# Filler matmuls on the tensor engine during the drain steps of the layer pipeline

A Trainium2 kernel in raw Bass, reviewed for correctness before it was run.

## The reference

~~~python
import numpy as np
import jax
import jax.numpy as jnp
def _softmax(x, axis=-1):
    return jax.nn.softmax(x, axis=axis)
def _gelu(x):
    return jax.nn.gelu(x, approximate=True)
def _silu(x):
    return jax.nn.silu(x)
def _sigmoid(x):
    return jax.nn.sigmoid(x)
def _layernorm(x, axis=-1, eps=1e-05):
    m = jnp.mean(x, axis=axis, keepdims=True)
    v = jnp.var(x, axis=axis, keepdims=True)
    return (x - m) / jnp.sqrt(v + eps)
def _scatter_add(tgt, idx, src, axis=0):
    return tgt.at[idx].add(src)
def _segment_sum(src, seg, n):
    return jax.ops.segment_sum(src, seg, n)
kernel_name = 'mk_sandwich_d1_jaxref_r8_123417'
def setup_inputs(seed: int=0):
    np.random.seed(seed)
    _w = jnp.asarray
    def _L0_attn_setup():
        import jax, jax.numpy as jnp
        import numpy as np
        EPS = 1e-08
        def rms_norm_multihead(x, weight):
            x32 = x.astype(jnp.float32)
            normed = x32 * jax.lax.rsqrt(jnp.mean(x32 * x32, axis=-1, keepdims=True) + EPS)
            return normed.astype(x.dtype) * weight
        key = jax.random.key(seed)
        k0, k1, k2 = jax.random.split(key, 3)
        B, L, D, H = (2, 128, 128, 16)
        d = D // H
        X = jax.random.normal(k0, (B, L, D), dtype=jnp.float32)
        Wq = jax.random.normal(k1, (D, D), dtype=jnp.float32) * 0.02
        Wv = jax.random.normal(k2, (D, D), dtype=jnp.float32) * 0.02
        q_norm_w = jnp.ones((H, d), dtype=jnp.float32)
        v_norm_w = jnp.ones((H, d), dtype=jnp.float32)
        return {'X': X, 'Wq': Wq, 'Wv': Wv, 'q_norm_w': q_norm_w, 'v_norm_w': v_norm_w}
    _L0_attn_in = _L0_attn_setup()
    def _L0_ffn_setup():
        import jax, jax.numpy as jnp
        import numpy as np
        DIM = 128
        DEPTH = 6
        HEADS = 16
        DIM_HEAD = 64
        WINDOW = 32
        INNER = HEADS * DIM_HEAD
        DIM_INNER = int(DIM * 4 * 2 / 3)
        QK_SCALE = 8.0
        def shift_tokens(t):
            a, s = jnp.split(t, 2, -1)
            s = jnp.pad(s, ((0, 0), (1, 0), (0, 0)))[:, :-1]
            return jnp.concatenate([a, s], -1)
        def l2norm(t):
            return t / jnp.maximum(jnp.linalg.norm(t, axis=-1, keepdims=True), 1e-12)
        def rotate_half(x):
            x1, x2 = jnp.split(x, 2, -1)
            return jnp.concatenate([-x2, x1], -1)
        def rotary_tables(n):
            half = jnp.arange(0, DIM_HEAD, 2, dtype=jnp.float32)
            inv_freq = 1.0 / 10000.0 ** (half / DIM_HEAD)
            t = jnp.arange(n, dtype=jnp.float32)
            freqs = t[:, None] * inv_freq[None, :]
            freqs = jnp.concatenate([freqs, freqs], -1)
            base_scale = (half + 0.4 * DIM_HEAD) / (1.4 * DIM_HEAD)
            power = (t - n // 2) / (WINDOW // 2)
            scale = base_scale[None, :] ** power[:, None]
            scale = jnp.concatenate([scale, scale], -1)
            return (freqs, scale)
        def local_attention(q, k, v):
            b, h, n, d = q.shape
            w = WINDOW
            nw = n // w
            bq = q.reshape(b, h, nw, w, d)
            bk = k.reshape(b, h, nw, w, d)
            bv = v.reshape(b, h, nw, w, d)
            def look(t):
                p = jnp.pad(t, ((0, 0), (0, 0), (1, 0), (0, 0), (0, 0)))
                return jnp.concatenate([p[:, :, :nw], p[:, :, 1:]], axis=3)
            bk2, bv2 = (look(bk), look(bv))
            seq = jnp.arange(n).reshape(nw, w)
            seq_p = jnp.pad(seq, ((1, 0), (0, 0)), constant_values=-1)
            jt = jnp.concatenate([seq_p[:nw], seq_p[1:]], axis=1)
            it = seq[:, :, None]
            jb = jt[:, None, :]
            mask = (it < jb) | (it > jb + w) | (jb == -1)
            sim = jnp.einsum('bhwie,bhwje->bhwij', bq, bk2) * QK_SCALE
            sim = jnp.where(mask, -jnp.finfo(sim.dtype).max, sim)
            attn = jax.nn.softmax(sim, -1)
            out = jnp.einsum('bhwij,bhwje->bhwie', attn, bv2)
            return out.reshape(b, h, n, d)
        def attn_layer(x, Wqkv, qs, ksc, Wo):
            b, n, _ = x.shape
            qkv = x @ Wqkv
            q, k, v = jnp.split(qkv, 3, -1)
            sh = lambda t: t.reshape(b, n, HEADS, DIM_HEAD).transpose(0, 2, 1, 3)
            q, k, v = (sh(q), sh(k), sh(v))
            q = l2norm(q) * qs
            k = l2norm(k) * ksc
            freqs, scale = rotary_tables(n)
            cos, sin = (jnp.cos(freqs), jnp.sin(freqs))
            q = q * cos * scale + rotate_half(q) * sin * scale
            inv = 1.0 / scale
            k = k * cos * inv + rotate_half(k) * sin * inv
            out = local_attention(q, k, v)
            out = out.transpose(0, 2, 1, 3).reshape(b, n, INNER)
            return out @ Wo
        def ffn_layer(x, g, bln, W1, b1, W2, b2):
            mu = x.mean(-1, keepdims=True)
            var = ((x - mu) ** 2).mean(-1, keepdims=True)
            xn = (x - mu) / jnp.sqrt(var + 1e-05) * g + bln
            hg = xn @ W1 + b1
            a, gate = jnp.split(hg, 2, -1)
            return a * jax.nn.gelu(gate, approximate=False) @ W2 + b2
        key = jax.random.key(seed)
        ks = jax.random.split(key, 8)
        B, N = (2, 256)
        init = lambda k, shape: jax.random.normal(k, shape, jnp.float32) * 0.02
        return {'x': jax.random.normal(ks[0], (B, N, DIM), jnp.float32), 'Wqkv': init(ks[1], (DEPTH, DIM, 3 * INNER)), 'q_scale': jnp.ones((DEPTH, DIM_HEAD), jnp.float32), 'k_scale': jnp.ones((DEPTH, DIM_HEAD), jnp.float32), 'Wo': init(ks[2], (DEPTH, INNER, DIM)), 'ln_g': jnp.ones((DEPTH, DIM), jnp.float32), 'ln_b': jnp.zeros((DEPTH, DIM), jnp.float32), 'W1': init(ks[3], (DEPTH, DIM, 2 * DIM_INNER)), 'b1': jnp.zeros((DEPTH, 2 * DIM_INNER), jnp.float32), 'W2': init(ks[4], (DEPTH, DIM_INNER, DIM)), 'b2': jnp.zeros((DEPTH, DIM), jnp.float32)}
    _L0_ffn_in = _L0_ffn_setup()
    _d = {'L0_attn_X': _L0_attn_in['X'], 'L0_attn_Wq': _L0_attn_in['Wq'], 'L0_attn_Wv': _L0_attn_in['Wv'], 'L0_attn_q_norm_w': _L0_attn_in['q_norm_w'], 'L0_attn_v_norm_w': _L0_attn_in['v_norm_w'], 'L0_ffn_Wqkv': _L0_ffn_in['Wqkv'], 'L0_ffn_q_scale': _L0_ffn_in['q_scale'], 'L0_ffn_k_scale': _L0_ffn_in['k_scale'], 'L0_ffn_Wo': _L0_ffn_in['Wo'], 'L0_ffn_ln_g': _L0_ffn_in['ln_g'], 'L0_ffn_ln_b': _L0_ffn_in['ln_b'], 'L0_ffn_W1': _L0_ffn_in['W1'], 'L0_ffn_b1': _L0_ffn_in['b1'], 'L0_ffn_W2': _L0_ffn_in['W2'], 'L0_ffn_b2': _L0_ffn_in['b2']}
    _x0 = _d['L0_attn_X']
    _d['L0_attn_X'] = jax.random.normal(jax.random.fold_in(jax.random.key(seed), 1), (2, 1024, 128), dtype=_x0.dtype)
    del _x0
    return _d
def reference(L0_attn_X, L0_attn_Wq, L0_attn_Wv, L0_attn_q_norm_w, L0_attn_v_norm_w, L0_ffn_Wqkv, L0_ffn_q_scale, L0_ffn_k_scale, L0_ffn_Wo, L0_ffn_ln_g, L0_ffn_ln_b, L0_ffn_W1, L0_ffn_b1, L0_ffn_W2, L0_ffn_b2):
    def _L0_attn_ref(X, Wq, Wv, q_norm_w, v_norm_w):
        import jax, jax.numpy as jnp
        import numpy as np
        EPS = 1e-08
        def rms_norm_multihead(x, weight):
            x32 = x.astype(jnp.float32)
            normed = x32 * jax.lax.rsqrt(jnp.mean(x32 * x32, axis=-1, keepdims=True) + EPS)
            return normed.astype(x.dtype) * weight
        B, L, D = X.shape
        H, d = q_norm_w.shape
        K = X.reshape(B, L, H, d)
        Q = rms_norm_multihead((X @ Wq.T).reshape(B, L, H, d), q_norm_w)
        V = rms_norm_multihead((X @ Wv.T).reshape(B, L, H, d), v_norm_w)
        W = jnp.cumsum(jnp.einsum('blhd,blhe->blhde', K, V), axis=1)
        out = jnp.einsum('blhd,blhde->blhe', Q, W).reshape(B, L, D)
        return out
    def _L0_ffn_ref(x, Wqkv, q_scale, k_scale, Wo, ln_g, ln_b, W1, b1, W2, b2):
        import jax, jax.numpy as jnp
        import numpy as np
        DIM = 128
        DEPTH = 6
        HEADS = 16
        DIM_HEAD = 64
        WINDOW = 32
        INNER = HEADS * DIM_HEAD
        DIM_INNER = int(DIM * 4 * 2 / 3)
        QK_SCALE = 8.0
        def shift_tokens(t):
            a, s = jnp.split(t, 2, -1)
            s = jnp.pad(s, ((0, 0), (1, 0), (0, 0)))[:, :-1]
            return jnp.concatenate([a, s], -1)
        def l2norm(t):
            return t / jnp.maximum(jnp.linalg.norm(t, axis=-1, keepdims=True), 1e-12)
        def rotate_half(x):
            x1, x2 = jnp.split(x, 2, -1)
            return jnp.concatenate([-x2, x1], -1)
        def rotary_tables(n):
            half = jnp.arange(0, DIM_HEAD, 2, dtype=jnp.float32)
            inv_freq = 1.0 / 10000.0 ** (half / DIM_HEAD)
            t = jnp.arange(n, dtype=jnp.float32)
            freqs = t[:, None] * inv_freq[None, :]
            freqs = jnp.concatenate([freqs, freqs], -1)
            base_scale = (half + 0.4 * DIM_HEAD) / (1.4 * DIM_HEAD)
            power = (t - n // 2) / (WINDOW // 2)
            scale = base_scale[None, :] ** power[:, None]
            scale = jnp.concatenate([scale, scale], -1)
            return (freqs, scale)
        def local_attention(q, k, v):
            b, h, n, d = q.shape
            w = WINDOW
            nw = n // w
            bq = q.reshape(b, h, nw, w, d)
            bk = k.reshape(b, h, nw, w, d)
            bv = v.reshape(b, h, nw, w, d)
            def look(t):
                p = jnp.pad(t, ((0, 0), (0, 0), (1, 0), (0, 0), (0, 0)))
                return jnp.concatenate([p[:, :, :nw], p[:, :, 1:]], axis=3)
            bk2, bv2 = (look(bk), look(bv))
            seq = jnp.arange(n).reshape(nw, w)
            seq_p = jnp.pad(seq, ((1, 0), (0, 0)), constant_values=-1)
            jt = jnp.concatenate([seq_p[:nw], seq_p[1:]], axis=1)
            it = seq[:, :, None]
            jb = jt[:, None, :]
            mask = (it < jb) | (it > jb + w) | (jb == -1)
            sim = jnp.einsum('bhwie,bhwje->bhwij', bq, bk2) * QK_SCALE
            sim = jnp.where(mask, -jnp.finfo(sim.dtype).max, sim)
            attn = jax.nn.softmax(sim, -1)
            out = jnp.einsum('bhwij,bhwje->bhwie', attn, bv2)
            return out.reshape(b, h, n, d)
        def attn_layer(x, Wqkv, qs, ksc, Wo):
            b, n, _ = x.shape
            qkv = x @ Wqkv
            q, k, v = jnp.split(qkv, 3, -1)
            sh = lambda t: t.reshape(b, n, HEADS, DIM_HEAD).transpose(0, 2, 1, 3)
            q, k, v = (sh(q), sh(k), sh(v))
            q = l2norm(q) * qs
            k = l2norm(k) * ksc
            freqs, scale = rotary_tables(n)
            cos, sin = (jnp.cos(freqs), jnp.sin(freqs))
            q = q * cos * scale + rotate_half(q) * sin * scale
            inv = 1.0 / scale
            k = k * cos * inv + rotate_half(k) * sin * inv
            out = local_attention(q, k, v)
            out = out.transpose(0, 2, 1, 3).reshape(b, n, INNER)
            return out @ Wo
        def ffn_layer(x, g, bln, W1, b1, W2, b2):
            mu = x.mean(-1, keepdims=True)
            var = ((x - mu) ** 2).mean(-1, keepdims=True)
            xn = (x - mu) / jnp.sqrt(var + 1e-05) * g + bln
            hg = xn @ W1 + b1
            a, gate = jnp.split(hg, 2, -1)
            return a * jax.nn.gelu(gate, approximate=False) @ W2 + b2
        for i in range(DEPTH):
            x = attn_layer(shift_tokens(x), Wqkv[i], q_scale[i], k_scale[i], Wo[i]) + x
            x = ffn_layer(shift_tokens(x), ln_g[i], ln_b[i], W1[i], b1[i], W2[i], b2[i]) + x
        return x
    x = L0_attn_X
    x = x + _layernorm(_L0_attn_ref(_layernorm(x, axis=-1), L0_attn_Wq, L0_attn_Wv, L0_attn_q_norm_w, L0_attn_v_norm_w), axis=-1)
    x = x + _layernorm(_L0_ffn_ref(_layernorm(x, axis=-1), L0_ffn_Wqkv, L0_ffn_q_scale, L0_ffn_k_scale, L0_ffn_Wo, L0_ffn_ln_g, L0_ffn_ln_b, L0_ffn_W1, L0_ffn_b1, L0_ffn_W2, L0_ffn_b2), axis=-1)
    return x
_drawn_inputs = setup_inputs
def setup_inputs(seed=0):
    import zlib
    import numpy as np
    out = dict(_drawn_inputs(seed))
    spreads = {'L0_attn_q_norm_w': (1.0, 0.2),
     'L0_attn_v_norm_w': (1.0, 0.2),
     'L0_ffn_q_scale': (1.0, 0.6),
     'L0_ffn_k_scale': (1.0, 0.6),
     'L0_ffn_ln_g': (1.0, 0.6),
     'L0_ffn_ln_b': (0.0, 0.8),
     'L0_ffn_b1': (0.0, 0.8),
     'L0_ffn_b2': (0.0, 0.346)}
    factors = {'L0_ffn_W1': 4.488, 'L0_ffn_W2': 4.424}
    for name, (base, spread) in spreads.items():
        noise = np.random.default_rng([zlib.crc32(name.encode()), seed]).standard_normal(out[name].shape)
        drawn = base * np.exp(spread * noise) if base else spread * noise
        out[name] = jnp.asarray(drawn.astype(out[name].dtype))
    for name, factor in factors.items():
        out[name] = (out[name] * factor).astype(out[name].dtype)
    return out
~~~

## The kernel before

This version passed the check below.

Parts that the change does not touch are left out, as marked.

~~~python
from contextlib import ExitStack
import concourse.bass as bass
from concourse import mybir
ALU = mybir.AluOpType
ACT = mybir.ActivationFunctionType
AX = mybir.AxisListType
F32 = mybir.dt.float32
I32 = mybir.dt.int32
P = 128
LAYERS = 6
BATCH, SEQ = 2, 1024
BPB = SEQ // P
NB = BATCH * BPB
PARTS = 4
PB = NB // PARTS
STEPS = LAYERS * NB
PAIRS = STEPS // 2
PPL = NB // 2
PPB = BPB // 2
W2 = 2 * P
HEADS, DH = 16, 64
INNER = HEADS * DH
FT = INNER // P
WIN = 32
NW = P // WIN
FF = 341
FFT = [(0, 128), (128, 128), (256, FF - 256)]
LH, LD = 16, 8
LG = 4
LGH = LH // LG
SPREADS = 16 * 2 * (NW + 1)
MASKED = -4e37
SCORE_SCALE = 8.0
QK_ROOTS = 4 * HEADS
ROOTS = QK_ROOTS + 3
NEWTON = 3
ROOT_OPS = 3 + 3 * NEWTON
GUESS = float(0x5f3759df - 2 ** 22 - 2 ** 30)
def bcast(ap, axis, count):
    wide = ap.unsqueeze(axis)
    shape = list(wide.shape)
# ... lines 42 to 45 left out
def build(nc, x_in, wqv_in, lin_w_in, wqkv_in, scales_in, wo_in, w1_in, b1_in, w2_in, cols_in,
          square_in, head_in, head_cols_in, window_in, rope_in, out):
    with ExitStack() as ctx:
        def sb(name, shape, stack=ctx):
            return stack.enter_context(nc.sbuf_tensor(name, shape, F32))
        def sem(name, stack=ctx):
            return stack.enter_context(nc.semaphore(name))
# ... lines 53 to 63 left out
class Weights:
    def __init__(self, nc, ctx, wqkv_in, scales_in, wo_in, w1_in, b1_in, w2_in, cols_in, window_in, rope_in):
        def sb(name, shape):
            return ctx.enter_context(nc.sbuf_tensor(name, shape, F32))
        def sem(name):
            return ctx.enter_context(nc.semaphore(name))
# ... lines 70 to 103 left out
class Norm:
    def __init__(self, nc, ctx, tag, eps):
        self.eps = eps
        def sb(name, shape):
            return ctx.enter_context(nc.sbuf_tensor(f"{tag}_{name}", shape, F32))
        def sem(name):
            return ctx.enter_context(nc.semaphore(f"{tag}_{name}"))
# ... lines 111 to 139 left out
def linear_attention(nc, x_in, wqv_in, lin_w_in, square_in, head_in, head_cols_in, weights,
# ... lines 141 to 143 left out
    with ExitStack() as ctx:
        def sb(name, shape):
            return ctx.enter_context(nc.sbuf_tensor(name, shape, F32))
        def sem(name):
            return ctx.enter_context(nc.semaphore(name))
# ... lines 149 to 175 left out
        ps = ctx.enter_context(nc.psum_tensor("ps_lin", [P, 4096], F32))
# ... lines 177 to 202 left out
        def has_block(n):
            return not isinstance(n, int) or 0 <= n < NB
        def run(eng, step):
            for n in range(2):
# ... lines 207 to 233 left out
        def _(pe):
# ... lines 235 to 240 left out
            def project(q):
                pe.wait_ge(keysT_copied, q + 1)
                for n in range(PB):
                    last = pe.matmul(qv_place(q)[:, n * 2 * P:(n + 1) * 2 * P],
                                     xnT[:, (q * PB + n) * P:(q * PB + n + 1) * P], wqv[:, :],
                                     start=True, stop=True)
                last.then_inc(qv_done, 1)
            turn_keys(0)
# ... lines 249 to 259 left out
            def score(n, u):
                pe.wait_ge(k_staged, n + 1)
                pe.wait_ge(heads_cut, n + 1)
                for g in range(LG):
                    if not (isinstance(n, int) and n == 0):
                        pe.wait_ge(causal_cut, LG * (n - 1) + g + 1)
                    group = slice(g * (P // LG), (g + 1) * (P // LG))
                    pe.matmul(psa[:, g * 512:(g + 1) * 512], k_feat[group, u, :], q_heads[group, u, :, :],
                              start=True, stop=True).then_inc(scored, 1)
            def turn_back(n):
                pe.wait_ge(oT_copied, n + 1)
                if not (isinstance(n, int) and n == 0):
                    pe.wait_ge(out_copied, n)
                pe.matmul(ps_turn, oT[:, :], center_w[:, :], start=True, stop=True).then_inc(out_turned, 1)
            def outputs(n, u):
                pe.wait_ge(state_kept, n + 1)
                pe.wait_ge(v_cut, n + 1)
                pe.wait_ge(causal_cut, LG * (n + 1))
                if not (isinstance(n, int) and n == 0):
                    pe.wait_ge(oT_copied, n)
                pe.matmul(ps_out, state[:, :], qT[:, bass.ds(n * P, P)], start=True, stop=False,
                          skip_group_check=True)
                for h in range(LGH):
                    for g in range(LG):
                        rows = slice(g * (P // LG), (g + 1) * (P // LG))
                        last = pe.matmul(ps_out[rows, :], v_heads[:, u, g, h, :], scores[:, u, LGH * g + h, :],
                                         start=False, stop=(h == LGH - 1), skip_group_check=True)
                last.then_inc(out_done, 1)
                if not (isinstance(n, int) and n == 0):
                    pe.wait_ge(delta_cut, n)
                pe.matmul(ps_state, k_tok[:, u, :], v_tok[:, u, :], start=True, stop=True)\
                  .then_inc(state_done, 1)
            def step(n, u):
# ... lines 293 to 404 left out
        def _(dve):
# ... lines 406 to 426 left out
            dve.wait_ge(c_loaded, 48)
            dve.tensor_tensor(center_w[:, :], ident, mean_w, ALU.subtract).then_inc(center_set, 1)
            def cut_scores(n, u):
                for g in range(LG):
                    dve.wait_ge(scored, LG * n + g + 1)
                    if not (isinstance(n, int) and n < 2):
                        dve.wait_ge(out_done, n - 1)
                    dve.tensor_tensor(scores[:, u, LGH * g:LGH * (g + 1), :],
# ... lines 435 to 441 left out
            for b in range(BATCH):
                base = b * BPB
                dve.memset(state[:, :], 0.0).then_inc(state_kept, 1)
                def step(n, u):
# ... lines 446 to 448 left out
                    dve.tensor_tensor(delta[:, :], ps_state, head_blocks, ALU.mult).then_inc(delta_cut, 1)
                    if not (isinstance(n, int) and (n + 1) % BPB == 0):
                        dve.wait_ge(delta_cut, n + 1)
                        dve.wait_ge(state_kept, n + 1)
# ... lines 453 to 513 left out
def layers(nc, weights, xT, ident, mean_w, center_w, eps):
    with ExitStack() as ctx:
        def sb(name, shape):
            return ctx.enter_context(nc.sbuf_tensor(name, shape, F32))
        def sem(name):
            return ctx.enter_context(nc.semaphore(name))
        def psum(name):
            return ctx.enter_context(nc.psum_tensor(name, [P, 1024], F32))
# ... lines 522 to 541 left out
        pT = sb("pT", [P, 2, FT, P])
        attnT = sb("attnT", [P, FT, W2])
        mid = sb("mid", [P, BATCH * (SEQ + 1)])
        xs2 = sb("xs2", [P, W2])
        xc = sb("xc", [P, 3, W2])
        xcsq = sb("xcsq", [P, W2])
        xhat = sb("xhat", [P, W2])
        xn2 = sb("xn2", [P, W2])
        gate = sb("gate", [P, 3, W2])
        hid = sb("hid", [P, 3, W2])
        r0, r1, r2, pm = psum("r0"), psum("r1"), psum("r2"), psum("pm")
        pm_norm, pm_out = pm[:, 0:512], pm[:, 512:1024]
        minus_half, root_t = pm_out[:, 0:ROOTS], pm_out[:, ROOTS:2 * ROOTS]
        names = (
# ... lines 556 to 558 left out
            "center_done var_done rstd_spread up_done down_done "
            "staged1 qT_copied kT_copied k_carried q_squared k_squared v_copied exped pT_copied attnT_copied "
            "staged2 xc_squared xn2_ready gelued warmed warmed_exp "
            "cleared tabled q_turned k_turned q_summed k_summed refined "
# ... lines 563 to 565 left out
        S = {name: sem(name) for name in names}
# ... lines 567 to 569 left out
        LAG, FILLED, BEHIND = 2, 6, 4
        def runs(m):
            return not isinstance(m, int) or 0 <= m < PAIRS
        def first(n):
            return isinstance(n, int) and n == 0
        def run(eng, step):
            for m in range(FILLED):
                step(m)
            with eng.Fori(FILLED, PAIRS) as m:
                step(m)
            for m in range(PAIRS, PAIRS + BEHIND):
                step(m)
        def pair_at(m):
            return (m % PPL) * W2 + (m % PPL) // PPB
        @block.sync
        def _(sp):
# ... lines 586 to 588 left out
            def spread_v(n, u):
                turn = n + 1 if isinstance(n, int) else sp.snap(n + 1)
                sp.wait_ge(S["v_copied"], turn)
                sp.wait_ge(S["attended"], turn)
# ... lines 593 to 605 left out
            with sp.Fori(0, LAYERS - 1) as layer:
# ... lines 607 to 626 left out
                weights.load_w2(sp, following)
            with sp.Fori((STEPS - NB) // 2 + 3, STEPS // 2) as j:
                spread_v(2 * j, 0)
                spread_v(2 * j + 1, 1)
        @block.tensor
        def _(pe):
            def project(n, u, k, dst, done):
                pe.wait_ge(S["staged1"], n + 1)
                pe.wait_ge(S["wqkv_loaded"], 16 * (n // NB + 1))
                for c in range(2):
                    w = wqkv[:, bass.ds((n // NB) % 2, 1), k * INNER + c * 512:k * INNER + (c + 1) * 512]
                    pe.matmul(dst[:, c * 512:(c + 1) * 512], xs1[:, u, :], w.rearrange("p a n -> p (a n)"),
                              start=True, stop=True).then_inc(S[done], 1)
            def transpose_all(dst, src, done):
                for f in range(FT):
# ... lines 642 to 652 left out
            def score(n, u, dst):
# ... lines 654 to 658 left out
                for f in range(FT):
                    for s in range(2):
                        half = slice(DH * s, DH * (s + 1))
                        at = 512 * s + 2 * WIN * f
                        for w in range(NW):
                            rows = slice(WIN * w, WIN * (w + 1))
                            last = pe.matmul(dst[rows, at:at + 2 * WIN], qT[half, u, f, rows],
                                             kT[half, u, f, WIN * w:WIN * (w + 2)], start=True, stop=True)
                last.then_inc(S["scores_done"], 1)
            def attend(n, u, dst):
# ... lines 669 to 671 left out
                for i in range(FT // 2):
                    for w in range(NW):
                        for s in range(2):
                            for e in range(2):
# ... lines 676 to 678 left out
                                last = pe.matmul(dst[DH * s:DH * (s + 1), at + WIN * w:at + WIN * (w + 1)],
                                                 vwin[half, u, w, 2 * i + s, :],
                                                 pT[half, u, (FT // 2) * s + i, rows], start=True, stop=True)
                last.then_inc(S["attended"], 1)
            def out_project(m):
                pe.wait_ge(S["attnT_copied"], 2 * (m + 1))
                pe.wait_ge(S["wo_loaded"], 16 * (m // PPL + 1))
                for f in range(FT):
                    last = pe.matmul(pm_out[:, 0:W2], wo[:, f, :], attnT[:, (f % 2) * (FT // 2) + f // 2, :],
                                     start=(f == 0), stop=(f == FT - 1))
                last.then_inc(S["wo_done"], 1)
            def ff_center(m):
                pe.wait_ge(S["staged2"], m + 1)
                pe.matmul(pm_out[:, 0:W2], center_w[:, :], xs2[:, :], start=True, stop=True)\
                  .then_inc(S["center_done"], 1)
            def ff_var(m):
                pe.wait_ge(S["xc_squared"], m + 1)
                for u in range(2):
                    last = pe.matmul(pm_norm[:, u:u + 1], xcsq[:, u * P:(u + 1) * P], mean_w[:, 0:1],
                                     start=True, stop=True)
                last.then_inc(S["var_done"], 1)
            def spread_rstd(m):
                pe.wait_ge(S["refined"], ROOT_OPS * (m + LAG + 1))
                for u in range(2):
                    last = pe.matmul(pm_norm[:, u * P:(u + 1) * P],
                                     root[:, QK_ROOTS + u + 1:QK_ROOTS + u + 2].broadcast_to([P, P]), ident,
                                     start=True, stop=True)
                last.then_inc(S["rstd_spread"], 1)
            def ff_up(m, t, dst):
                if t == 0:
                    pe.wait_ge(S["xn2_ready"], m + 1)
                    pe.wait_ge(S["w1_loaded"], 16 * (m // PPL + 1))
                at, rows = FFT[t]
                for half in range(2):
                    last = pe.matmul(dst[0:rows, half * W2:(half + 1) * W2],
                                     w1[:, half * FF + at:half * FF + at + rows], xn2[:, :], start=True, stop=True)
                last.then_inc(S["up_done"], 1)
            def ff_down(m):
                pe.wait_ge(S["gated"], 3 * (m + 1))
                pe.wait_ge(S["w2_loaded"], 48 * (m // PPL + 1))
                for t, (at, rows) in enumerate(FFT):
                    last = pe.matmul(pm_norm[:, 0:W2], w2[0:rows, t, :], hid[0:rows, t, :], start=(t == 0),
                                     stop=(t == 2))
                last.then_inc(S["down_done"], 1)
            def step(m):
                if runs(m - 2):
                    if runs(m - 1):
                        pe.wait_ge(S["v_copied"], 2 * m)
                    elif runs(m - 1):
                        pe.wait_ge(S["q_turned"], 3 * (2 * m))
                    elif runs(m - 3):
                        pe.wait_ge(S["attnT_copied"], 2 * m - 4)
                    elif runs(m - 1):
                        pe.wait_ge(S["k_turned"], 3 * (2 * m - 1))
                    elif runs(m - 3):
                        pe.wait_ge(S["pT_copied"], 2 * m - 4)
                    else:
                        pe.wait_ge(S["v_copied"], 2 * m - 2)
                    turn_probs(2 * m - 3, 1, r1)
                if runs(m):
                    if runs(m - 1):
                        pe.wait_ge(S["k_turned"], 3 * (2 * m))
                    elif runs(m - 2):
                        pe.wait_ge(S["masked"], 2 * m - 2)
                    elif runs(m - 2):
                        pe.wait_ge(S["kT_copied"], 2 * m - 2)
                    elif runs(m - 2):
                        pe.wait_ge(S["qT_copied"], 2 * m - 2)
                    elif runs(m - 1):
                        pe.wait_ge(S["q_turned"], 3 * (2 * m - 1))
                    elif runs(m - 2):
                        pe.wait_ge(S["k_turned"], 3 * (2 * m - 2))
                    elif runs(m - 3):
                        pe.wait_ge(S["masked"], 2 * m - 4)
                    elif runs(m - 3):
                        pe.wait_ge(S["kT_copied"], 2 * m - 4)
                    elif runs(m - 3):
                        pe.wait_ge(S["qT_copied"], 2 * m - 4)
                    elif runs(m - 2):
                        pe.wait_ge(S["q_turned"], 3 * (2 * m - 3))
                    project(2 * m, 0, 0, r0, "q_proj")
                if runs(m - 4):
                    if runs(m - 5):
                        pe.wait_ge(S["x_ready"], PPL + m - 4)
                    elif runs(m - 3):
                        pe.wait_ge(S["refined"], ROOT_OPS * (m - 1) + 2)
                    else:
                        pe.wait_ge(S["hatted"], m - 3)
                    ff_up(m - 4, 0, pm_norm)
                if runs(m - 1):
                    if runs(m - 2):
                        pe.wait_ge(S["attnT_copied"], 2 * m - 3)
                    elif runs(m - 2):
                        pe.wait_ge(S["pT_copied"], 2 * m - 3)
                    else:
                        pe.wait_ge(S["v_copied"], 2 * m - 1)
                    turn_q(2 * m - 2, 0, r2)
                if runs(m):
                    if runs(m - 2):
                        pe.wait_ge(S["pT_copied"], 2 * m - 2)
                    elif runs(m - 1):
                        pe.wait_ge(S["v_copied"], 2 * m)
                    elif runs(m - 1):
                        pe.wait_ge(S["q_turned"], 3 * (2 * m))
                    elif runs(m - 3):
                        pe.wait_ge(S["attnT_copied"], 2 * m - 4)
                    elif runs(m - 1):
                        pe.wait_ge(S["k_turned"], 3 * (2 * m - 1))
                    elif runs(m - 3):
                        pe.wait_ge(S["pT_copied"], 2 * m - 4)
                    elif runs(m - 2):
                        pe.wait_ge(S["v_copied"], 2 * m - 2)
                    elif runs(m - 2):
                        pe.wait_ge(S["q_turned"], 3 * (2 * m - 2))
                    elif runs(m - 4):
                        pe.wait_ge(S["attnT_copied"], 2 * m - 6)
                    elif runs(m - 2):
                        pe.wait_ge(S["k_turned"], 3 * (2 * m - 3))
                    project(2 * m, 0, 1, r1, "k_proj")
                if runs(m - 1):
                    pe.wait_ge(S["qT_copied"], 2 * m - 1)
                    turn_k(2 * m - 2, 0, r2)
                if runs(m - 4):
                    if runs(m - 3):
                        pe.wait_ge(S["xc_squared"], m - 2)
                    elif runs(m - 3):
                        pe.wait_ge(S["residual1"], m - 2)
                    elif runs(m - 5):
                        pe.wait_ge(S["gated"], 3 * (m - 5) + 2)
                    else:
                        pe.wait_ge(S["xc_squared"], m - 3)
                    pe.wait_ge(S["refined"], ROOT_OPS * (min(m, PAIRS + LAG) if isinstance(m, int) else m))
                    ff_up(m - 4, 1, pm_out)
                if runs(m - 1):
                    if runs(m):
                        pe.wait_ge(S["q_turned"], 3 * (2 * m + 1))
                    else:
                        pe.wait_ge(S["k_turned"], 3 * (2 * m))
                    turn_q(2 * m - 1, 1, r0)
                if runs(m - 4):
                    pe.wait_ge(S["gated"], 3 * (m - 4) + 1)
                    ff_up(m - 4, 2, pm_norm)
                if runs(m - 1):
                    score(2 * m - 2, 0, r2)
                    pe.wait_ge(S["qT_copied"], 2 * m)
                    turn_k(2 * m - 1, 1, r0)
                if runs(m - 2):
                    if runs(m):
                        pe.wait_ge(S["k_turned"], 3 * (2 * m + 1))
                    attend(2 * m - 3, 1, r1)
                if runs(m - 1):
                    score(2 * m - 1, 1, r0)
                if runs(m):
                    if runs(m - 1):
                        pe.wait_ge(S["masked"], 2 * m - 1)
                    elif runs(m - 1):
                        pe.wait_ge(S["kT_copied"], 2 * m - 1)
                    elif runs(m - 1):
                        pe.wait_ge(S["qT_copied"], 2 * m - 1)
                    elif runs(m - 2):
                        pe.wait_ge(S["attnT_copied"], 2 * m - 3)
                    elif runs(m - 2):
                        pe.wait_ge(S["pT_copied"], 2 * m - 3)
                    elif runs(m - 1):
                        pe.wait_ge(S["v_copied"], 2 * m - 1)
                    elif runs(m - 2):
                        pe.wait_ge(S["masked"], 2 * m - 3)
                    elif runs(m - 2):
                        pe.wait_ge(S["kT_copied"], 2 * m - 3)
                    elif runs(m - 2):
                        pe.wait_ge(S["qT_copied"], 2 * m - 3)
                    elif runs(m - 3):
                        pe.wait_ge(S["attnT_copied"], 2 * m - 5)
                    elif runs(m - 3):
                        pe.wait_ge(S["pT_copied"], 2 * m - 5)
# ... lines 854 to 856 left out
                    if runs(m - 2):
                        pe.wait_ge(S["attnT_copied"], 2 * m - 2)
                    else:
                        pe.wait_ge(S["k_turned"], 3 * (2 * m + 1))
                    project(2 * m + 1, 1, 0, r1, "q_proj")
                if runs(m - 2):
                    if runs(m - 4):
                        pe.wait_ge(S["gated"], 3 * (m - 4) + 2)
                    elif runs(m - 3):
                        pe.wait_ge(S["xc_squared"], m - 2)
                    elif runs(m - 3):
                        pe.wait_ge(S["residual1"], m - 2)
                    elif runs(m - 5):
                        pe.wait_ge(S["gated"], 3 * (m - 5) + 2)
                    elif runs(m - 4):
                        pe.wait_ge(S["xc_squared"], m - 3)
                    elif runs(m - 4):
                        pe.wait_ge(S["residual1"], m - 3)
                    pe.wait_ge(S["refined"], ROOT_OPS * (min(m, PAIRS + LAG) if isinstance(m, int) else m))
                    out_project(m - 2)
                if runs(m):
                    if runs(m - 1):
                        pe.wait_ge(S["masked"], 2 * m)
                    elif runs(m - 1):
                        pe.wait_ge(S["kT_copied"], 2 * m)
                    elif runs(m - 1):
                        pe.wait_ge(S["qT_copied"], 2 * m)
                    else:
                        pe.wait_ge(S["q_turned"], 3 * (2 * m + 1))
                    project(2 * m + 1, 1, 1, r0, "k_proj")
                if runs(m - 1):
                    if runs(m):
                        pe.wait_ge(S["v_copied"], 2 * m + 1)
                    else:
                        pe.wait_ge(S["masked"], 2 * m - 1)
                    turn_probs(2 * m - 2, 0, r2)
                if runs(m - 3):
                    if runs(m - 4):
                        pe.wait_ge(S["gated"], 3 * (m - 4) + 3)
                    elif runs(m - 4):
                        pe.wait_ge(S["gated"], 3 * (m - 4) + 1)
                    elif runs(m - 5):
                        pe.wait_ge(S["x_ready"], PPL + m - 4)
                    spread_rstd(m - 3)
                if runs(m - 2):
                    ff_center(m - 2)
                if runs(m):
                    pe.wait_ge(S["q_turned"], 3 * (2 * m + 2))
                    project(2 * m + 1, 1, 2, r1, "v_proj")
                if runs(m - 2):
                    if runs(m - 3):
                        pe.wait_ge(S["hatted"], m - 2)
                    elif runs(m - 4):
                        pe.wait_ge(S["gated"], 3 * (m - 4) + 3)
                    elif runs(m - 4):
                        pe.wait_ge(S["gated"], 3 * (m - 4) + 1)
                    elif runs(m - 5):
                        pe.wait_ge(S["x_ready"], PPL + m - 4)
                    elif runs(m - 3):
                        pe.wait_ge(S["refined"], ROOT_OPS * (m - 1) + 2)
                    elif runs(m - 4):
                        pe.wait_ge(S["hatted"], m - 3)
                    elif runs(m - 5):
                        pe.wait_ge(S["gated"], 3 * (m - 5) + 3)
                    elif runs(m - 5):
                        pe.wait_ge(S["gated"], 3 * (m - 5) + 1)
                    elif runs(m - 6):
                        pe.wait_ge(S["x_ready"], PPL + m - 5)
                    elif runs(m - 4):
                        pe.wait_ge(S["refined"], ROOT_OPS * (m - 2) + 2)
                    ff_var(m - 2)
                if runs(m - 1):
                    attend(2 * m - 2, 0, r2)
                if runs(m - 4):
                    if runs(m - 2):
                        pe.wait_ge(S["refined"], ROOT_OPS * (m) + 2)
                    elif runs(m - 3):
                        pe.wait_ge(S["hatted"], m - 2)
                    else:
                        pe.wait_ge(S["gated"], 3 * (m - 4) + 3)
                    ff_down(m - 4)
            run(pe, step)
        @block.scalar
        def _(act):
            def stage(n, u):
                act.wait_ge(S["x_ready"], n // 2 + 1)
                at = pair_at(n // 2) + u * P
                act.activation(xs1[0:64, u, :], xT[0:64, bass.ds(at + 1, P)], ACT.Copy)
                act.activation(xs1[64:P, u, :], xT[64:P, bass.ds(at, P)], ACT.Copy).then_inc(S["staged1"], 1)
            def copy_k(n, u, src):
                if first(n):
                    act.wait_ge(S["cleared_pool"], 2)
                act.wait_ge(S["kT_done"], n + 1)
                if not isinstance(n, int) or n >= 2:
                    act.wait_ge(S["scores_done"], n - 1)
                act.activation(kT[:, u, :, WIN:WIN + P], src[:, :].rearrange("p (f t) -> p f t", f=FT), ACT.Copy)\
                   .then_inc(S["kT_copied"], 1)
            def carry_k(n, u):
                act.wait_ge(S["kT_copied"], n + 1)
                if not first(n):
                    act.wait_ge(S["scores_done"], n)
                act.activation(kT[:, 1 - u, :, 0:WIN], kT[:, u, :, P:P + WIN], ACT.Copy).then_inc(S["k_carried"], 1)
            def square(n, k, src, proj, summed, done):
                if not first(n):
                    act.wait_ge(S[summed], n)
                for c in range(2):
                    act.wait_ge(S[proj], 2 * n + c + 1)
                    last = act.activation(squares[:, k, c * 512:(c + 1) * 512], src[:, c * 512:(c + 1) * 512],
# ... lines 965 to 970 left out
            def copy_v(m, u, src):
                n = 2 * m + u
                if first(n):
                    act.wait_ge(S["cleared_pool"], 1)
                if not isinstance(n, int) or n >= 4:
                    act.wait_ge(S[f"v_spread{u}"], SPREADS * (m - 1))
                if not isinstance(n, int) or n >= 3:
                    act.wait_ge(S[f"v_spread{1 - u}"], SPREADS * (m - 1 + u))
                kept = vtok[:, bass.ds((n % 4) * INNER, INNER)].rearrange("p (e i x) -> p i e x", e=2, i=FT // 2)
# ... lines 980 to 989 left out
            def copy_q(n, u, src):
                act.wait_ge(S["qT_done"], n + 1)
                if not isinstance(n, int) or n >= 2:
                    act.wait_ge(S["scores_done"], n - 1)
                act.activation(qT[:, u, :, :].rearrange("p f t -> p (f t)"), src[:, :], ACT.Copy)\
# ... lines 995 to 999 left out
            def copy_attn(n, u, src):
                act.wait_ge(S["attended"], n + 3)
                act.activation(attnT[:, :, u * P:(u + 1) * P], src[:, :].rearrange("p (f t) -> p f t", f=FT),
                               ACT.Copy).then_inc(S["attnT_copied"], 1)
            def stage2(m):
                act.wait_ge(S["residual1"], m + 1)
                at = pair_at(m)
                act.activation(xs2[0:64, :], mid[0:64, bass.ds(at + 1, W2)], ACT.Copy)
                act.activation(xs2[64:P, :], mid[64:P, bass.ds(at, W2)], ACT.Copy).then_inc(S["staged2"], 1)
            def ff_square(m):
                act.wait_ge(S["center_done"], m + 1)
                act.activation(xc[:, bass.ds(m % 3, 1), :].rearrange("p a t -> p (a t)"), pm_out[:, 0:W2], ACT.Copy)
                act.activation(xcsq[:, :], pm_out[:, 0:W2], ACT.Square).then_inc(S["xc_squared"], 1)
            def ff_affine(m):
                act.wait_ge(S["hatted"], m + 1)
                layer = m // PPL
                act.activation(xn2[:, :], xhat[:, :], ACT.Identity, scale=cols[:, 0, bass.ds(layer, 1)],
                               bias=cols[:, 1, bass.ds(layer, 1)]).then_inc(S["xn2_ready"], 1)
            def load_gelu(m):
# ... lines 1019 to 1025 left out
            def ff_gelu(m, t, src):
# ... lines 1027 to 1029 left out
                at, rows = FFT[t]
                act.activation(gate[0:rows, t, :], src[0:rows, W2:2 * W2], ACT.Gelu,
                               bias=b1[0:rows, t, bass.ds(2 * (m // PPL) + 1, 1)]).then_inc(S["gelued"], 1)
            def step(m):
# ... lines 1034 to 1041 left out
                if runs(m):
                    square_q(2 * m, 0, r0)
                if runs(m - 1):
                    copy_q(2 * m - 2, 0, r2)
# ... lines 1046 to 1049 left out
                if runs(m - 1):
                    copy_k(2 * m - 2, 0, r2)
                    carry_k(2 * m - 2, 0)
                    copy_q(2 * m - 1, 1, r0)
                if runs(m):
                    stage(2 * m + 1, 1)
                if runs(m - 1):
                    copy_k(2 * m - 1, 1, r0)
                if runs(m - 4):
                    ff_gelu(m - 4, 1, pm_out)
# ... lines 1060 to 1073 left out
                if runs(m):
                    square_k(2 * m + 1, 1, r0)
                if runs(m - 1):
                    copy_probs(2 * m - 2, 0, r2)
# ... lines 1078 to 1089 left out
        def _(dve):
# ... lines 1091 to 1095 left out
            def turn_cos(n, u, k, src, squared, turned, transposed):
                dve.wait_ge(S["tabled"], n + 1)
                dve.wait_ge(S[squared], n + 1)
                if not isinstance(n, int) or n >= 2:
                    dve.wait_ge(S[transposed], n - 1)
                dve.tensor_tensor(rot[:, u, k, :, :, :].rearrange("p h a d -> p h (a d)"),
# ... lines 1102 to 1164 left out
            def residual1(m):
                dve.wait_ge(S["wo_done"], m + 1)
                at = pair_at(m) + 1
                dve.tensor_tensor(mid[:, bass.ds(at, W2)], pm_out[:, 0:W2], xT[:, bass.ds(at, W2)], ALU.add)\
                   .then_inc(S["residual1"], 1)
            def ff_norm(m):
# ... lines 1171 to 1173 left out
                dve.tensor_tensor(xhat[:, :], xc[:, bass.ds(m % 3, 1), :].rearrange("p a t -> p (a t)"),
                                  pm_norm[:, 0:W2], ALU.mult).then_inc(S["hatted"], 1)
            def ff_gate(m, t, src):
                dve.wait_ge(S["gelued"], 3 * m + t + 1)
                at, rows = FFT[t]
                dve.scalar_tensor_tensor(out=hid[0:rows, t, :], in0=src[0:rows, 0:W2],
                                         scalar=b1[0:rows, t, bass.ds(2 * (m // PPL), 1)],
                                         in1=gate[0:rows, t, :], op0=ALU.add, op1=ALU.mult)\
                   .then_inc(S["gated"], 1)
            def residual2(m):
                dve.wait_ge(S["down_done"], m + 1)
                at = pair_at(m) + 1
                dve.scalar_tensor_tensor(out=xT[:, bass.ds(at, W2)], in0=pm_norm[:, 0:W2],
                                         scalar=cols[:, 2, bass.ds(m // PPL, 1)],
                                         in1=mid[:, bass.ds(at, W2)], op0=ALU.add, op1=ALU.add)\
                   .then_inc(S["x_ready"], 1)
            def step(m):
                if runs(m):
                    tables(2 * m, 0)
                    tables(2 * m + 1, 1)
                    turn_cos(2 * m, 0, 0, r0, "q_squared", "q_turned", "qT_done")
                    turn_sin(2 * m, 0, 0, r0, "q_turned", "q_added")
                if runs(m - 4):
                    ff_gate(m - 4, 0, pm_norm)
# ... lines 1198 to 1206 left out
                if runs(m - 1):
                    mask(2 * m - 1, 1, r0)
                    largest(2 * m - 1, 1)
                    sums(2 * m - 2, 0)
# ... lines 1211 to 1220 left out
                if runs(m):
                    turn_sin(2 * m + 1, 1, 0, r1, "q_turned", "q_added")
                    turn_cos(2 * m + 1, 1, 1, r0, "k_squared", "k_turned", "kT_done")
                if runs(m - 3):
                    ff_norm(m - 3)
                if runs(m):
                    turn_sin(2 * m + 1, 1, 1, r0, "k_turned", "k_added")
                    norm_square(2 * m + 1, 1, 1, "k_folded", "k_summed")
                if runs(m) or runs(m - 2):
# ... lines 1230 to 1311 left out
def last_norm(nc, x1, xT, center_w, eps, out):
    with ExitStack() as ctx:
        y = ctx.enter_context(nc.sbuf_tensor("y", [P, NB, P], F32))
        ps = ctx.enter_context(nc.psum_tensor("ps_last", [P, NB * P], F32))
        turned = ctx.enter_context(nc.semaphore("turned"))
        added = ctx.enter_context(nc.semaphore("added"))
        stored = ctx.enter_context(nc.semaphore("stored"))
# ... lines 1319 to 1325 left out
        def _(pe):
            for q in range(PARTS):
                for n in range(q * PB, (q + 1) * PB):
                    at = columns(n)
                    last = pe.matmul(ps[:, n * P:(n + 1) * P], xT[:, at:at + P], center_w[:, :],
                                     start=True, stop=True)
                last.then_inc(turned, 1)
        @block.scalar
# ... lines 1334 to 1385 left out
def kernel(L0_attn_X, L0_attn_Wq, L0_attn_Wv, L0_attn_q_norm_w, L0_attn_v_norm_w, L0_ffn_Wqkv,
# ... lines 1387 to 1409 left out
    args = [nc.dram_tensor(name, v.shape, mybir.dt.from_np(v.dtype), kind="ExternalInput").ap()
            for name, v in laid.items()]
    out = nc.dram_tensor("out_x", (BATCH * SEQ, P), F32, kind="ExternalOutput").ap()
# ... lines 1413 to 1416 left out
~~~

## The change

In the last two steps of the layer pipeline the tensor engine has little work and waits between feed-forward matmuls, so its clock may drop back. The change adds `busy(m, count)`, which issues spare matmuls of `center_w` by `xn2` into `r0` ahead of those waits. A wait on `attnT_copied` at the first drain step establishes that the attention side has finished with `r0`. The results are never read, so the output should be unchanged.

~~~diff
--- before.py
+++ after.py
@@ -719,9 +719,15 @@
                 for t, (at, rows) in enumerate(FFT):
                     last = pe.matmul(pm_norm[:, 0:W2], w2[0:rows, t, :], hid[0:rows, t, :], start=(t == 0),
                                      stop=(t == 2))
                 last.then_inc(S["down_done"], 1)
+            def busy(m, count):
+                if isinstance(m, int) and m >= PAIRS + 2:
+                    for _ in range(count):
+                        pe.matmul(r0[:, 0:W2], center_w[:, :], xn2[:, :], start=True, stop=True)
             def step(m):
+                if isinstance(m, int) and m == PAIRS + 2:
+                    pe.wait_ge(S["attnT_copied"], STEPS)
                 if runs(m - 2):
                     if runs(m - 1):
                         pe.wait_ge(S["v_copied"], 2 * m)
                     elif runs(m - 1):
@@ -757,8 +763,9 @@
                     elif runs(m - 2):
                         pe.wait_ge(S["q_turned"], 3 * (2 * m - 3))
                     project(2 * m, 0, 0, r0, "q_proj")
                 if runs(m - 4):
+                    busy(m, 2)
                     if runs(m - 5):
                         pe.wait_ge(S["x_ready"], PPL + m - 4)
                     elif runs(m - 3):
                         pe.wait_ge(S["refined"], ROOT_OPS * (m - 1) + 2)
@@ -798,8 +805,9 @@
                 if runs(m - 1):
                     pe.wait_ge(S["qT_copied"], 2 * m - 1)
                     turn_k(2 * m - 2, 0, r2)
                 if runs(m - 4):
+                    busy(m, 1)
                     if runs(m - 3):
                         pe.wait_ge(S["xc_squared"], m - 2)
                     elif runs(m - 3):
                         pe.wait_ge(S["residual1"], m - 2)
@@ -815,8 +823,9 @@
                     else:
                         pe.wait_ge(S["k_turned"], 3 * (2 * m))
                     turn_q(2 * m - 1, 1, r0)
                 if runs(m - 4):
+                    busy(m, 1)
                     pe.wait_ge(S["gated"], 3 * (m - 4) + 1)
                     ff_up(m - 4, 2, pm_norm)
                 if runs(m - 1):
                     score(2 * m - 2, 0, r2)
@@ -890,8 +899,9 @@
                     else:
                         pe.wait_ge(S["masked"], 2 * m - 1)
                     turn_probs(2 * m - 2, 0, r2)
                 if runs(m - 3):
+                    busy(m, 2)
                     if runs(m - 4):
                         pe.wait_ge(S["gated"], 3 * (m - 4) + 3)
                     elif runs(m - 4):
                         pe.wait_ge(S["gated"], 3 * (m - 4) + 1)
@@ -927,8 +937,9 @@
                     ff_var(m - 2)
                 if runs(m - 1):
                     attend(2 * m - 2, 0, r2)
                 if runs(m - 4):
+                    busy(m, 3)
                     if runs(m - 2):
                         pe.wait_ge(S["refined"], ROOT_OPS * (m) + 2)
                     elif runs(m - 3):
                         pe.wait_ge(S["hatted"], m - 2)
~~~

## The check

The check is the build for the chip, then a run in the instruction-level simulator with its race detector on. The run must end, and the outputs must be finite and agree with the reference within bounds. The ways it can end:

A. it passes
B. a data race: two accesses to the same memory (SBUF, PSUM or DRAM) that nothing orders, a PSUM bank conflict among them
C. a semaphore race: a wait that different increments can meet, or an increment or clear that is not ordered with a wait and can change what the wait sees
D. deadlock or hang: instructions wait on each other for ever, whether the build finds the cycle, the simulator stops, or the run times out
E. NaN or inf turns up in an output or on the way
F. wrong values: finite, but they differ from the reference by more than the check allows
G. a read of memory that was never written or still holds another tile's data, or an access out of bounds
H. the build refuses the kernel: no space, an operand or instruction that the hardware rules do not allow, or a check of the builder such as low-precision accumulation
I. the chip stops the program with an error

## The review, before the run

Constants: NB = 16, STEPS = 96, PAIRS = 48, PPL = 8, ROOT_OPS = 12. `run` unrolls m = 48..51 after the Fori. `busy` acts only for integer m >= 50, so the loop body is unchanged. It issues 2+1+1+2+3 = 9 matmuls at m = 50 and 2+1+1+3 = 7 at m = 51.

**r0 (output).** The last attention use is `score(95, 1, r0)` at m = 48, read by `mask(2 * m - 1, 1, r0)` on DVE. `attnT_copied` reaching 96 follows attend(95), which follows the probabilities and hence that mask. PE already waits for 96 in `out_project(47)` at m = 49 (`2 * (m + 1)`), so the new wait is redundant but sound. Nothing shown reads r0 later. Safe.

**Shape and group.** The operands are [128,128] and [128,256] fp32. The output is 256 fp32 columns in one bank, with start and stop both set. Safe.

**Semaphores and deadlock.** `busy` increments nothing, and the new wait is already satisfied from step 49. All old counts are unchanged. Safe.

**center_w (stationary operand).** It was set long before and is constant here. Safe.

**xn2 (moving operand).** This buffer has one slot. ACT writes it in `ff_affine(m)`, whose only wait is `act.wait_ge(S["hatted"], m + 1)`. PE used to read it only in `ff_up`, after `pe.wait_ge(S["xn2_ready"], m + 1)`. The overwrite was safe because `spread_rstd(m-3)` follows all of `ff_up(m-4)`, and `ff_affine(m-3)` follows `spread_rstd` through `ff_norm`. The fillers read xn2 outside that window.

- m = 50, `busy(m, 3)` before `ff_down(46)`: PE has just issued `spread_rstd(47)`. That releases `ff_norm(47)` on DVE, which makes `hatted` 48, and then `ff_affine(47)` on ACT overwrites xn2.
  - Between `spread_rstd(47)` and these three matmuls PE waits for nothing, because `runs(48)` and `runs(49)` are false and so ff_center, ff_var and attend are skipped.
  - The wait `pe.wait_ge(S["hatted"], m - 2)` (48) stands after `busy`. It would not prove `xn2_ready` anyway.
  - In the other direction, `ff_affine(47)` cannot be held behind the fillers through DVE: the first later PE increment is `down_done` 47, and that `ff_down` itself waits for `hatted` 48. No shown ACT tail work waits on `down_done` or `x_ready`. The read and the write are unordered.
  - Overlap in time is also plausible. Three 256-column fp32 matmuls start at once, while one short DVE multiply and one ACT pass follow the same release.
- m = 51, `busy(m, 2)` before `ff_up(47, 0)`: the wait `xn2_ready` 48 is inside `ff_up`, after the fillers. PE has seen `hatted` 48, which proves only that xhat is ready. The same `ff_affine(47)` write is unordered with these reads.
- m = 50, `busy(m, 2)` before `ff_up(46, 0)`: this has the same form against `ff_affine(46)` and `xn2_ready` 47. Left-out ACT lines could order it if ff_affine(46) precedes ff_square(47), since `ff_var(47)` waits `xc_squared` 48. It is doubtful, but the case does not rest on it.
- The single fillers before `ff_up(.,1)` and `ff_up(.,2)` come after the `xn2_ready` wait and before the next release. They are safe, as is `busy(m, 2)` before `spread_rstd(47)`, which PE's order puts ahead of the release.
- `busy(m, 3)` at m = 51 is safe because no ff_affine remains.

**Numerics.** The filler results are discarded and xn2 already holds finite data from earlier pairs. `ff_up` still waits properly, so the outputs should stay correct. Any failure would come from the race detector rather than the comparison.

**Least trusted place:** `busy(m, 3)` at m = 50, reading xn2 directly after `spread_rstd(47)`. Reading a constant such as `center_w` or `ident` as the moving operand would have avoided the hazard.

Chances: A 9%, B 86%, C 1%, D 1%, E 0.5%, F 1%, G 0.5%, H 0.5%, I 0.5%.

Forecast: B

## The result

The version failed with a data race.

~~~text
RaceCondition: Single-core race (core 0)
READ(xn2) without proper synchronization with prior op WRITE(xn2) which is Activation instruction #1954, but this READ is only synchronized with Activation instructions through #1953.
Prior Instruction I-5410 : ACT Activation wait:S[hatted]>=47 out=[dt.float32@xn2_set:[[256, 128], [1, 256]]] in=[dt.float32@xhat_set:[[256, 128], [1, 256]], dt.float32@cols_set+11:[[18, 128], [1, 1]], dt.float32@cols_set+5:[[18, 128], [1, 1]], 0] func=ActivationFunctionType.Identity  update:S[xn2_ready]++1
Current Instruction I-4576 :  PE Matmult wait:S[attnT_copied]>=96 out=[dt.float32@r0_set:[[1024, 128], [1, 256]]] in=[dt.float32@xn2_set:[[256, 128], [1, 256]], dt.float32@center_w_set:[[128, 128], [1, 128]]] start_tensor_calc=True stop_tensor_calc=True tile_size=(128, 128) tile_position=(0, 0) 
~~~

## The repair

A later version passed the same check. Against the failing version:

~~~diff
--- before.py
+++ after.py
@@ -717,19 +717,19 @@
                 pe.wait_ge(S["gated"], 3 * (m + 1))
                 pe.wait_ge(S["w2_loaded"], 48 * (m // PPL + 1))
                 for t, (at, rows) in enumerate(FFT):
                     last = pe.matmul(pm_norm[:, 0:W2], w2[0:rows, t, :], hid[0:rows, t, :], start=(t == 0),
                                      stop=(t == 2))
                 last.then_inc(S["down_done"], 1)
             def busy(m, count):
                 if isinstance(m, int) and m >= PAIRS + 2:
                     for _ in range(count):
-                        pe.matmul(r0[:, 0:W2], center_w[:, :], xn2[:, :], start=True, stop=True)
+                        pe.matmul(r0[:, 0:W2], center_w[:, :], wqkv[:, (LAYERS - 1) % 2, 0:W2], start=True, stop=True)
             def step(m):
                 if isinstance(m, int) and m == PAIRS + 2:
                     pe.wait_ge(S["attnT_copied"], STEPS)
                 if runs(m - 2):
                     if runs(m - 1):
                         pe.wait_ge(S["v_copied"], 2 * m)
                     elif runs(m - 1):
                         pe.wait_ge(S["q_turned"], 3 * (2 * m))
                     elif runs(m - 3):
~~~

## Why

The fault is the moving operand in `pe.matmul(r0[:, 0:W2], center_w[:, :], xn2[:, :], start=True, stop=True)`. The buffer `xn2` has one slot, and `ff_affine` on the scalar engine rewrites it for each pair. Its only wait is `act.wait_ge(S["hatted"], m + 1)`. The ordinary reader `ff_up` first waits `pe.wait_ge(S["xn2_ready"], m + 1)`. Some fillers read `xn2` without any such wait.

Both instructions in the message can be counted out.
- The write waits for `hatted` at 47, so it is `ff_affine(46)`.
- The read carries `attnT_copied>=96`, writes `r0` and takes `center_w`, so it is a filler. That wait stands at the head of step m = 50. There `runs(48)` and `runs(50)` are false, so the next tensor instruction is the first matmul of `busy(m, 2)`, ahead of `ff_up(46, 0)`.

The order of events follows from step 49.
- `spread_rstd(46)` releases `ff_norm(46)`, which brings `hatted` to 47 and so releases `ff_affine(46)`.
- The tensor engine goes on to `ff_center(47)`, `ff_var(47)` and `ff_down(45)`. Before `ff_var(47)` it waits for `hatted` at 47, which is the signal that starts the write, not the one that ends it. It also waits for `xc_squared` at 48.
- Step 50 then starts with the filler. The wait for `xn2_ready` at 47 comes later, inside `ff_up(46, 0)`.

The tool says that the read is ordered only with scalar instructions through #1953, while the write is #1954. The tensor engine had already observed `ff_square(47)` through `xc_squared` at 48. If that instruction had followed `ff_affine(46)` in scalar order, the write would have been covered. So `ff_affine(46)` evidently comes after `ff_square(47)`. The scalar step lines that would show this directly are left out.

The new wait on `attnT_copied` does not help. It concerns `r0`, and `out_project(47)` had already waited for 96 at m = 49.

By the shown lines two more groups are unordered in the same way: `busy(m, 3)` at m = 50 and `busy(m, 2)` at m = 51, both against `ff_affine(47)`. The run names one pair, so neither was confirmed separately.

The repair changes one operand, from `xn2[:, :]` to `wqkv[:, (LAYERS - 1) % 2, 0:W2]`. With LAYERS = 6 that is slot 1, the layer-5 weights, 256 columns wide as before. The tensor engine has already waited for that load: `project` waits `wqkv_loaded` for `16 * (n // NB + 1)`, which is 96 for n = 95, and that projection lies at m = 47. The load lines are left out, but the repaired version passes, so the checker found no later write in conflict. The filler now reads data that is finished and stays put. This is a cure, because no unordered access is left in the fillers.

The output `r0`, the stationary operand `center_w`, the counts and the `attnT_copied` wait are unchanged in the passing version, so none of them was the fault. Waiting for `xn2_ready` at 47 before the reported fillers would order that pair, but it could use up some of the idle time they were meant to fill, and the fillers against `ff_affine(47)` would need 48 (not run).

## On a chip

By the code shown, the outputs should survive on a chip: a torn read of `xn2` would reach only `r0`, which no shown later line reads, while `ff_up` still waits for `xn2_ready`. This rests on the code alone; no chip run is shown.

## The review in hindsight

The forecast and the cause were right. The deciding step was to list the writer of `xn2` beside the new readers and see that the fillers stand outside the `xn2_ready` wait. The suggestion to read a constant operand is what the repair does in kind.

The tool named a different filler from the one marked least trusted. The review rested on `busy(m, 3)` at m = 50 and said of the earlier site: "It is doubtful, but the case does not rest on it." That was fair. Whether `ff_affine(46)` precedes `ff_square(47)` depends on scalar step lines that are left out, and #1953 against #1954 points to the order that leaves the read exposed. The review could have noted that `ff_var(47)` also waits for `hatted` at 47, the same start signal it explained for m = 51.

## What to carry to other kernels

An instruction whose result is thrown away still reads its operands, and each operand needs an order against its last and its next writer. When filler work is added ahead of existing waits, look for the operand's ready wait: if it stands after the filler, the filler may read outside the protected window. A wait for the signal that starts a write, like `hatted` here, does not order a read after that write. Prefer operands whose load the reading engine has already waited for and that are not written again, as the passing version did.
